# A change to a kernel

A Trainium2 kernel in raw Bass for eight cores. Each change is traced through the code before it is run; then its result is given, and at the end why.

## The inputs

From the reference program:

~~~python
kernel_name = 'mk_cond_resid_d2_seqx_r4_aa43ab'
_drawn_inputs = setup_inputs
def setup_inputs(seed: int=0):
    np.random.seed(seed)
    _w = jnp.asarray
    def _rec_inputs():
        import jax
        import jax.numpy as jnp
        _rk = jax.random.key(seed)
        x = -0.000125 + 0.9999 * jax.random.normal(jax.random.fold_in(_rk, 1), (4, 512, 256), jnp.float32)
        _lenS = 512 - jax.random.randint(jax.random.fold_in(_rk, 7), (4,), 0, max(1, 512 // 4) + 1, jnp.int32)
        _lenS2 = 512 - jax.random.randint(jax.random.fold_in(_rk, 8), (4,), 0, max(1, 512 // 4) + 1, jnp.int32)
        cond_1024 = -0.00493535 + 1.00056 * jax.random.normal(jax.random.fold_in(_rk, 11), (4, 256), jnp.float32)
        return (x, cond_1024)
    x, cond_1024 = _rec_inputs()
    def _L0_cond_setup():
        import jax, jax.numpy as jnp
        import numpy as np
        N, T, D, H = (64, 128, 256, 256)
        key = jax.random.key(seed)
        k1, k2, k3, k4 = jax.random.split(key, 4)
        x = jax.random.normal(k1, (N, T, D), dtype=jnp.float32)
        h0 = jax.random.normal(k2, (N, H), dtype=jnp.float32)
        Wx = jax.random.normal(k3, (D, H), dtype=jnp.float32) / jnp.sqrt(jnp.float32(D))
        Wh = jax.random.normal(k4, (H, H), dtype=jnp.float32) / jnp.sqrt(jnp.float32(H))
        b = jnp.zeros((H,), dtype=jnp.float32)
        return {'x': x, 'h0': h0, 'Wx': Wx, 'Wh': Wh, 'b': b}
    _L0_cond_all = _L0_cond_setup()
    _L0_cond_in = {k: v for k, v in _L0_cond_all.items() if k in ('Wx', 'Wh', 'b')}
    del _L0_cond_all
    def _L1_cond_setup():
        import jax, jax.numpy as jnp
        import numpy as np
        LATENT = 256
        key = jax.random.key(seed)
        k1, k2, k3, k4 = jax.random.split(key, 4)
        B, T, D = (64, 128, LATENT)
        h_t = jax.random.normal(k1, (B, D), dtype=jnp.float32)
        z = jax.random.normal(k2, (B, T, D), dtype=jnp.float32)
        bound = 1.0 / np.sqrt(2 * D)
        W = jax.random.uniform(k3, (D, 2 * D), minval=-bound, maxval=bound, dtype=jnp.float32)
        b = jax.random.uniform(k4, (D,), minval=-bound, maxval=bound, dtype=jnp.float32)
        alpha = jnp.full((D,), 0.1, dtype=jnp.float32)
        return {'h_t': h_t, 'z': z, 'W': W, 'b': b, 'alpha': alpha}
    _L1_cond_all = _L1_cond_setup()
    _L1_cond_in = {k: v for k, v in _L1_cond_all.items() if k in ('W', 'b', 'alpha')}
    del _L1_cond_all
    return {'x': x, 'cond_1024': cond_1024, 'L0_cond_Wx': _L0_cond_in['Wx'], 'L0_cond_Wh': _L0_cond_in['Wh'], 'L0_cond_b': _L0_cond_in['b'], 'L1_cond_W': _L1_cond_in['W'], 'L1_cond_b': _L1_cond_in['b'], 'L1_cond_alpha': _L1_cond_in['alpha']}
def setup_inputs(seed=0):
    import zlib
    import numpy as np
    out = dict(_drawn_inputs(seed))
    spreads = {'L0_cond_b': (0.0, 0.1), 'L1_cond_alpha': (0.10000000149011612, 0.6)}
    factors = {'L1_cond_b': 22.538}
    for name, (base, spread) in spreads.items():
        noise = np.random.default_rng([zlib.crc32(name.encode()), seed]).standard_normal(out[name].shape)
        drawn = base * np.exp(spread * noise) if base else spread * noise
        out[name] = jnp.asarray(drawn.astype(out[name].dtype))
    for name, factor in factors.items():
        out[name] = (out[name] * factor).astype(out[name].dtype)
    return out
~~~

## The kernel

This version passes the check below. Lines that stand in the diff are not repeated here, as marked.

~~~python
import numpy as np
import concourse.bass as bass
from concourse import mybir
from contextlib import ExitStack
BATCH, TIME, D = 4, 512, 256
# ... lines 6 to 25 stand in the diff
    ACT = mybir.ActivationFunctionType
    ctx = ExitStack()
# ... lines 28 to 35 stand in the diff
        wh_sb = sb("wh_sb", [P, NC, D])
# ... lines 37 to 82 stand in the diff
        rest_loaded = sem("rest_loaded")
        w1z_loaded = sem("w1z_loaded")
        w1h_loaded = sem("w1h_loaded")
        idle_ready = sem("idle_ready")
        cleared = sem("cleared")
        begun = sem("begun")
        leak_made = sem("leak_made")
# ... lines 90 to 108 stand in the diff
        stored = sem("stored")
        checked = sem("checked")
        compared = sem("compared")
        counted = sem("counted")
        pe_told, act_told, sp_told = sem("pe_told"), sem("act_told"), sem("sp_told")
        sp_knows = sem("sp_knows")
        block = ctx.enter_context(nc.Block())
        def if_again(engine):
            return engine.If(engine.value_load(again[0:1, 0:1]) != 0)
        @block.sync
        def _(sp):
            def store(first):
                for begin, end in zip((0,) + STORE_ENDS, STORE_ENDS):
                    sp.wait_ge(out_added, first + end)
                    sp.dma_start(out[:, begin:end], out_cols[:, begin:end]).then_inc(stored, DMA_INC)
            sp.dma_start(wx_sb[:, :, :], wx).then_inc(x_loaded, DMA_INC)
# ... lines 125 to 133 stand in the diff
                sp.sem_inc(sp_knows, 1)
                store(STEPS)
                sp.wait_ge(stored, 2 * len(STORE_ENDS) * DMA_INC)
            sp.wait_ge(stored, len(STORE_ENDS) * DMA_INC)
        @block.gpsimd
# ... lines 139 to 241 stand in the diff
                        count_agreed()
                        pe.wait_ge(pe_told, 1)
                        pe.sem_inc(pe_told, -1)
                sweep(last=True)
# ... lines 246 to 390 stand in the diff
                    step = nc.vector.tensor_tensor(agreeing[:, part], apart[:, part], apart[:, part], ALU.mult)
                else:
                    step = nc.vector.tensor_scalar(apart[:, part], agreeing[:, part], AGREE * AGREE, 1.0, ALU.is_le, ALU.mult)
# ... lines 394 to 400 stand in the diff
                dve.sem_inc(counted, -1)
                nc.vector.tensor_scalar(again[:, :], count[0:1, 0:1], float(2 * D * (CHUNKS - 1)), 1.0, ALU.not_equal, ALU.mult).then_inc(checked, 1)
                dve.wait_ge(checked, 2 * COMPARING + 1)
# ... lines 404 to 460 stand in the diff
    out = nc.dram_tensor("out_dram", _SHAPES["x"], mybir.dt.float32, kind="ExternalOutput").ap()
    two_recurrences(nc, *ins, out)
    return nc
def kernel(x, cond_1024, L0_cond_Wx, L0_cond_Wh, L0_cond_b, L1_cond_W, L1_cond_b, L1_cond_alpha):
# ... lines 465 to 489 stand in the diff
~~~

## The check

Each version is built for the chip and then run in the instruction-level simulator with its race detector on. The run must end, and the outputs must be finite and agree with the reference within bounds. A version can fail by a data race, a semaphore race, a deadlock, NaN or inf, wrong values, a read of memory that it has not written, or a refusal by the build. The simulator fills memory that was never written with NaN and refuses most reads of bytes that still belong to an earlier tile.

## Change 1, to the kernel above

~~~diff
--- before.py
+++ after.py
@@ -6,20 +6,21 @@
 CORES = 8
 P = 128
 QUAD = 32
-NJ = P // QUAD
 NC = D // P
-FQ = D // NJ
-CHUNKS = QUAD
+CHUNKS = 64
 STEPS = TIME // CHUNKS
 LAG = 2
-SWEEPS = 4
+AHEAD = 3
+SWEEPS = 5
 AGREE = 2.0 ** -17
-FIRST = LAG + 2
-STORE_ENDS = 4, 8, 12, 15, 16
-RING = 4
+FIRST = AHEAD + 1
+STORE_ENDS = 2, 4, 6, 7, 8
 BANK = 512
 BURST = 7
 DMA_INC = 16
+WARM0 = AHEAD + LAG - 1
+def place(k):
+    return (k + AHEAD) % STEPS
 def two_recurrences(nc, x, wx, wh, w1h, w1z, vectors, out):
     fp32 = mybir.dt.float32
     ALU = mybir.AluOpType
@@ -28,8 +29,8 @@
     with ctx:
         def sb(name, shape, dtype=fp32):
             return ctx.enter_context(nc.sbuf_tensor(name, shape, dtype))
-        def pb(name):
-            return ctx.enter_context(nc.psum_tensor(name, [P, BANK], fp32))
+        def pb(name, banks=1):
+            return ctx.enter_context(nc.psum_tensor(name, [P, BANK] if banks == 1 else [P, banks, BANK], fp32))
         def sem(name):
             return ctx.enter_context(nc.semaphore(name))
         wx_sb = sb("wx_sb", [P, NC, D])
@@ -37,46 +38,48 @@
         w1h_sb = sb("w1h_sb", [P, NC, D])
         w1z_sb = sb("w1z_sb", [P, NC, D])
         x_cols = sb("x_cols", [P, STEPS, NC, CHUNKS])
-        vectors_sb = sb("vectors_sb", [P, 2 * FQ + 3 * NC])
-        bias0_rows = vectors_sb[:, 0:FQ]
-        bias1_rows = vectors_sb[:, FQ:2 * FQ]
-        bias0_cols, alpha_cols, cond_cols = (vectors_sb[:, 2 * FQ + i * NC:2 * FQ + (i + 1) * NC] for i in range(3))
+        vectors_sb = sb("vectors_sb", [P, 4 * NC])
+        bias0_cols, bias1_cols, alpha_cols, cond_cols = (vectors_sb[:, i * NC:(i + 1) * NC] for i in range(4))
         idle = sb("idle", [P, BANK], mybir.dt.bfloat16)
         warm = sb("warm", [P, 1])
         ones = sb("ones", [P, 1])
-        leak = sb("leak", [P, NC, CHUNKS])
-        xw_rows = sb("xw_rows", [P, STEPS, FQ])
+        leak = sb("leak", [P, NC])
+        leak_steps = sb("leak_steps", [P, NC])
+        xw = sb("xw", [P, STEPS, NC, CHUNKS])
         starts0 = sb("starts0", [P, NC, CHUNKS + 1])
         starts1 = sb("starts1", [P, NC, CHUNKS])
-        before0 = sb("before0", [P, NC, CHUNKS + 1])
+        before0 = sb("before0", [P, NC, CHUNKS])
         before1 = sb("before1", [P, NC, CHUNKS])
-        leak_steps = sb("leak_steps", [P, NC])
+        ends0 = sb("ends0", [P, NC, CHUNKS])
+        h0 = sb("h0", [P, STEPS - 1, NC, CHUNKS])
+        h1 = sb("h1", [P, STEPS, NC, CHUNKS])
+        z = sb("z", [P, STEPS, NC, CHUNKS])
+        gate = sb("gate", [P, NC, CHUNKS])
+        gated = sb("gated", [P, 2, NC, CHUNKS])
         squares = sb("squares", [P, 2, NC, CHUNKS])
         slopes = sb("slopes", [P, NC, CHUNKS])
         sloped = sb("sloped", [P, NC, CHUNKS])
         moves = sb("moves", [P, NC, CHUNKS])
-        h0 = sb("h0", [P, RING, NC, CHUNKS])
-        h1 = sb("h1", [P, STEPS, NC, CHUNKS])
-        zero_z = sb("zero_z", [P, STEPS, NC, CHUNKS, 2])
-        gate_leak = sb("gate_leak", [P, NC, CHUNKS, 2])
-        pre0 = sb("pre0", [P, FQ])
         out_cols = sb("out_cols", [P, STEPS, NC, CHUNKS])
         apart = sb("apart", [P, 2 * NC, CHUNKS - 1])
         agreeing = sb("agreeing", [P, 2 * NC, CHUNKS - 1])
         agreed = sb("agreed", [P, 1])
         again = sb("again", [1, 1], mybir.dt.int32)
         acc0 = pb("acc0")
-        acc1 = [pb(f"acc1_{i}") for i in range(2)]
-        pre1 = [pb(f"pre1_{c}") for c in range(NC)]
-        mixed = [pb(f"mixed_{c}") for c in range(NC)]
+        acc1 = [pb(f"acc1_{i}", NC) for i in range(2)]
+        mixed = pb("mixed", NC)
         xw_bank = pb("xw_bank")
         count = xw_bank
         def start0(k):
-            return starts0[:, :, 0:CHUNKS] if k == 0 else h0[:, (k - 1) % RING, :, :]
-        def end0(k):
-            return starts0[:, :, 1:CHUNKS + 1] if k == STEPS - 1 else h0[:, k % RING, :, :]
+            return starts0[:, :, 0:CHUNKS] if k == 0 else h0[:, k - 1, :, :]
+        def end0(k, last=False):
+            if k < STEPS - 1:
+                return h0[:, k, :, :]
+            return ends0[:, :, :] if last else starts0[:, :, 1:CHUNKS + 1]
         def start1(k):
-            return starts1[:, :, 0:CHUNKS] if k == 0 else h1[:, k - 1, :, :]
+            return starts1[:, :, :] if k == 0 else h1[:, k - 1, :, :]
+        def sum0(t):
+            return acc0[:, (t % 2) * D // 2:(t % 2 + 1) * D // 2]
         x_loaded = sem("x_loaded")
         vectors_loaded = sem("vectors_loaded")
         wh_loaded = sem("wh_loaded")
@@ -90,19 +93,15 @@
         x_multiplied = sem("x_multiplied")
         xw_ready = sem("xw_ready")
         seeded0 = sem("seeded0")
-        seeded1 = sem("seeded1")
         summed0 = sem("summed0")
         summed1 = sem("summed1")
-        turned0 = sem("turned0")
-        turned1 = sem("turned1")
         z_ready = sem("z_ready")
+        h0_known = sem("h0_known")
         h1_ready = sem("h1_ready")
-        h0_known = sem("h0_known")
-        h1_known = sem("h1_known")
-        leak_ready = sem("leak_ready")
+        h1_last = sem("h1_last")
         gate_ready = sem("gate_ready")
+        gated_ready = sem("gated_ready")
         mixed_ready = sem("mixed_ready")
-        h1_last = sem("h1_last")
         squared = sem("squared")
         slope_steps = sem("slope_steps")
         out_added = sem("out_added")
@@ -125,9 +124,9 @@
             sp.dma_start(x_cols[:, 0:FIRST], x[:, 0:FIRST]).then_inc(x_loaded, DMA_INC)
             sp.dma_start(vectors_sb[:, :], vectors).then_inc(vectors_loaded, DMA_INC)
             sp.dma_start(wh_sb[:, :, :], wh).then_inc(wh_loaded, DMA_INC)
+            sp.dma_start(x_cols[:, FIRST:STEPS], x[:, FIRST:STEPS]).then_inc(rest_loaded, DMA_INC)
             sp.dma_start(w1z_sb[:, :, :], w1z).then_inc(w1z_loaded, DMA_INC)
             sp.dma_start(w1h_sb[:, :, :], w1h).then_inc(w1h_loaded, DMA_INC)
-            sp.dma_start(x_cols[:, FIRST:STEPS], x[:, FIRST:STEPS]).then_inc(rest_loaded, DMA_INC)
             store(0)
             sp.wait_ge(sp_told, 1)
             with if_again(sp):
@@ -139,103 +138,95 @@
         def _(pool):
             pool.memset(idle[:, :], 0.0).then_inc(idle_ready, 1)
             pool.memset(ones[:, :], 1.0).then_inc(cleared, 1)
-            pool.memset(h1[:, STEPS - 1], 0.0).then_inc(cleared, 1)
-            pool.memset(squares[:, 0], 0.0).then_inc(squared, 1)
-            pool.memset(zero_z[:, :, :, :, :], 0.0).then_inc(cleared, 1)
         @block.tensor
         def _(pe):
-            def product(bank, cols, w, c, j, to=0, start=False):
-                return nc.tensor.matmul(bank[QUAD * j:QUAD * (j + 1), to:to + FQ], cols, w[:, c, FQ * j:FQ * (j + 1)],
-                                        start=start, stop=False, skip_group_check=True)
-            def multiply_x0():
-                for c in range(NC):
-                    for j in range(NJ):
-                        product(acc0, x_cols[:, 0, c, :], wx_sb, c, j, start=c == 0)
-            def multiply_x(bank, first, steps):
-                for i in range(steps):
+            def product(out, rows, w, c, o, start=False):
+                for j in range(P // QUAD):
+                    last = nc.tensor.matmul(out[QUAD * j:QUAD * (j + 1)], w[:, c, o * P + QUAD * j:o * P + QUAD * (j + 1)], rows,
+                                            start=start, stop=False, skip_group_check=True)
+                return last
+            def multiply_x(bank, k, steps):
+                for o in range(NC):
                     for c in range(NC):
-                        for j in range(NJ):
-                            last = product(bank, x_cols[:, (first + i) % STEPS, c, :], wx_sb, c, j, i * FQ, start=i == c == 0)
+                        last = product(bank[:, o * steps * CHUNKS:(o + 1) * steps * CHUNKS].rearrange("p (k r) -> p k r", r=CHUNKS),
+                                       x_cols[:, place(k):place(k) + steps, c, :], wx_sb, c, o, start=o == c == 0)
                 last.then_inc(x_multiplied, 1)
-            def multiply_z(u):
-                for c in range(NC):
-                    for j in range(NJ):
-                        product(acc1[u % 2], zero_z[:, u % STEPS, c, :, 1], w1z_sb, c, j)
             def recur0(t, seeds):
-                if seeds:
-                    pe.wait_ge(seeded0, seeds)
-                for c in range(NC):
-                    for j in range(NJ):
-                        last = product(acc0, start0(t % STEPS)[:, c, :], wh_sb, c, j)
+                pe.wait_ge(seeded0, seeds)
+                for o in range(NC):
+                    for c in range(NC):
+                        last = product(sum0(t)[:, o * CHUNKS:(o + 1) * CHUNKS], start0(t % STEPS)[:, c, :], wh_sb, c, o)
                 last.then_inc(summed0, 1)
+            def multiply_z(u, last=False):
+                for o in range(NC):
+                    for c in range(NC):
+                        done = product(acc1[u % 2][:, o, 0:CHUNKS], z[:, u % STEPS, c, :], w1z_sb, c, o)
+                if last:
+                    done.then_inc(summed1, NC)
             def recur1(u):
                 for c in range(NC):
                     pe.wait_ge(h1_ready, NC * u + c + 1)
-                    for j in range(NJ):
-                        last = product(acc1[u % 2], start1(u)[:, c, :], w1h_sb, c, j)
-                        if u == 0 and c == NC - 1 and j == 0:
-                            last.then_inc(h1_known, 1)
-                last.then_inc(summed1, 1)
-            def keep_clock(u, times):
-                for _ in range(times):
-                    nc.tensor.matmul(acc1[u % 2][:, FQ:BANK], idle[:, 0:P], idle[:, FQ:BANK], start=False, stop=False, skip_group_check=True)
-            def sweep(first=False, last=False):
+                    for o in range(NC):
+                        done = product(acc1[u % 2][:, o, 0:CHUNKS], start1(u)[:, c, :], w1h_sb, c, o)
+                        if c == NC - 1:
+                            done.then_inc(summed1, 1)
+            def sweep(last=False):
                 for j in range(STEPS):
                     recur1(j)
-                    if not last:
+                    if not last or j + LAG < STEPS:
                         recur0(j + LAG, j + 1)
-                    multiplying = first and j + FIRST <= STEPS
-                    if multiplying:
-                        if j == 0:
-                            pe.wait_ge(rest_loaded, DMA_INC)
-                        multiply_x(xw_bank, j + FIRST, 1)
-                    pe.wait_ge(seeded1, j + 1)
-                    if not multiplying:
-                        keep_clock(j + 1, 2 if last else 1)
-                    if not last:
+                    if not last or j + 1 < STEPS:
                         pe.wait_ge(z_ready, j + 1)
-                    multiply_z(j + 1)
-                if not last:
-                    keep_clock(STEPS, 3)
+                        multiply_z(j + 1)
                 pe.sem_inc(h1_ready, -NC * STEPS)
-                pe.sem_inc(seeded1, -STEPS)
-                if not last:
-                    pe.sem_inc(seeded0, -STEPS)
-                    pe.sem_inc(z_ready, -STEPS)
+                pe.sem_inc(seeded0, -(STEPS - LAG if last else STEPS))
+                pe.sem_inc(z_ready, -(STEPS - 1 if last else STEPS))
             def count_agreed():
                 pe.wait_ge(compared, 1)
                 pe.sem_inc(compared, -1)
                 nc.tensor.matmul(count[0:1, 0:1], agreed[:, :], ones[:, :], start=True, stop=True).then_inc(counted, 1)
-            def fill(banks, times):
-                for i in range(times):
-                    nc.tensor.matmul(banks[i % 2][:, :], idle[:, 0:P], idle[:, :], start=True, stop=True, skip_group_check=True)
+            def fill(bank):
+                nc.tensor.matmul(bank, idle[:, 0:P], idle[:, :], start=True, stop=True, skip_group_check=True)
             pe.wait_ge(idle_ready, 1)
-            fill(acc1, BURST)
+            fill(acc0[:, :])
+            for u in range(2):
+                for o in range(NC):
+                    fill(acc1[u][:, o, :])
+            for _ in range(BURST - 5):
+                fill(xw_bank[:, :])
             pe.wait_ge(x_loaded, 2 * DMA_INC)
-            multiply_x0()
+            multiply_x(xw_bank, STEPS - 3, 1)
+            multiply_x(mixed[:, 0, :], STEPS - 2, 2)
             pe.wait_ge(wh_loaded, DMA_INC)
-            pe.wait_ge(begun, 3 + NC)
-            recur0(0, 0)
-            fill(mixed, 2)
-            multiply_x(pre1[0], 1, 1)
-            multiply_x(pre1[1], 2, FIRST - 2)
-            recur0(1, 1)
-            pe.sem_inc(seeded0, -1)
+            recur0(-2, 1)
+            pe.wait_ge(rest_loaded, DMA_INC)
+            multiply_x(mixed[:, 1, :], 0, 2)
+            recur0(-1, 2)
+            pe.wait_ge(xw_ready, 2)
+            multiply_x(xw_bank, 2, 2)
+            pe.wait_ge(begun, 3)
+            recur0(0, 3)
             pe.wait_ge(w1z_loaded, DMA_INC)
-            pe.wait_ge(seeded1, 1)
-            pe.sem_inc(seeded1, -1)
             pe.wait_ge(z_ready, 1)
-            pe.sem_inc(z_ready, -1)
+            multiply_z(-1, last=True)
+            recur0(1, 4)
+            pe.wait_ge(xw_ready, 4)
+            multiply_x(xw_bank, 4, 1)
+            pe.sem_inc(seeded0, -WARM0)
+            pe.wait_ge(z_ready, 2)
             multiply_z(0)
+            pe.sem_inc(z_ready, -2)
             pe.wait_ge(w1h_loaded, DMA_INC)
-            sweep(first=True)
-            with pe.Fori(0, SWEEPS - 2):
+            with pe.Fori(0, SWEEPS - 1):
                 sweep()
             sweep(last=True)
             count_agreed()
             pe.wait_ge(pe_told, 1)
             pe.sem_inc(pe_told, -1)
             with if_again(pe):
+                pe.wait_ge(z_ready, 1)
+                multiply_z(0)
+                pe.sem_inc(z_ready, -1)
                 with pe.Fori(0, CHUNKS):
                     with if_again(pe):
                         sweep()
@@ -246,145 +237,125 @@
         @block.scalar
         def _(act):
             def seed0(t):
-                nc.scalar.activation(acc0[:, 0:FQ], xw_rows[:, (t - 1) % STEPS, :], ACT.Copy).then_inc(seeded0, 1)
-            def seed1(u):
-                nc.scalar.activation(acc1[u % 2][:, 0:FQ], bias1_rows, ACT.Copy).then_inc(seeded1, 1)
-            def step0(t, n, first=False):
-                act.wait_ge(turned0, n + 1)
-                tanh = nc.scalar.activation(end0(t % STEPS), pre0[:, :].rearrange("p (c r) -> p c r", c=NC), ACT.Tanh)
-                if first and t + 1 < STEPS:
-                    act.wait_ge(xw_ready, t + 1)
-                seed0(t + 1)
-                return tanh
-            def sweep(first=False, last=False):
+                nc.scalar.activation(sum0(t), xw[:, t % STEPS, :, :].rearrange("p c r -> p (c r)"), ACT.Copy).then_inc(seeded0, 1)
+            def step0(t, n, last=False):
+                act.wait_ge(summed0, n)
+                nc.scalar.activation(end0(t % STEPS, last), sum0(t).rearrange("p (c r) -> p c r", c=NC), ACT.Tanh).then_inc(h0_known, 1)
+            def open_gate(u, c, n):
+                act.wait_ge(summed1, NC * n + c + 1)
+                nc.scalar.activation(gate[:, c, :], acc1[u % 2][:, c, 0:CHUNKS], ACT.Sigmoid).then_inc(gate_ready, 1)
+            def sweep(n, m, first=False, last=False):
                 for j in range(STEPS):
                     for c in range(NC):
-                        act.wait_ge(turned1, NC * j + c + 1)
-                        nc.scalar.activation(gate_leak[:, c, :, 0], pre1[c][:, 0:CHUNKS], ACT.Sigmoid).then_inc(gate_ready, 1)
+                        open_gate(j, c, n + j)
                     if not last:
-                        nc.scalar.activation(squares[:, (j + 1) % 2], h1[:, (j - 1) % STEPS, :, :], ACT.Square).then_inc(squared, 1)
+                        if first and j == 0:
+                            square = nc.scalar.activation(squares[:, j % 2, :, 0:CHUNKS - 1], starts1[:, :, 1:CHUNKS], ACT.Square)
+                        else:
+                            square = nc.scalar.activation(squares[:, j % 2], h1[:, (j - 1) % STEPS, :, :], ACT.Square)
+                        square.then_inc(squared, 1)
                     for c in range(NC):
-                        act.wait_ge(mixed_ready, NC * j + c + 1)
-                        nc.scalar.activation(h1[:, j, c, :], mixed[c][:, 0:2 * CHUNKS].rearrange("p (r two) -> p r two", two=2)[:, :, 1], ACT.Tanh)\
+                        act.wait_ge(mixed_ready, NC * (n + j) + c + 1)
+                        nc.scalar.activation(h1[:, j, c, :], mixed[:, c, 0:CHUNKS], ACT.Tanh)\
                             .then_inc(h1_last if j == STEPS - 1 else h1_ready, 1)
-                    if last:
-                        after = nc.scalar.activation(warm[:, :], ones[:, :], ACT.Copy)
-                    else:
-                        after = step0(j + LAG, j, first)
-                    after.then_inc(h1_known, 1)
-                    seed1(j + 2)
-                act.sem_inc(turned1, -NC * STEPS)
-                act.sem_inc(mixed_ready, -NC * STEPS)
-                if not last:
-                    act.sem_inc(turned0, -STEPS)
+                    t = j + LAG
+                    if not last or t < STEPS:
+                        step0(t, m + j + 1, last)
+                    if not last or t + 1 < STEPS:
+                        if first and t + 1 == 4:
+                            act.wait_ge(xw_ready, 5)
+                        seed0(t + 1)
             act.wait_ge(cleared, 1)
             nc.scalar.activation(warm[:, :], ones[:, :], ACT.Sigmoid)
             act.wait_ge(vectors_loaded, DMA_INC)
-            act.wait_ge(turned0, 1)
+            act.wait_ge(x_multiplied, 1)
             for c in range(NC):
-                nc.scalar.activation(end0(0)[:, c, :], pre0[:, c * CHUNKS:(c + 1) * CHUNKS], ACT.Tanh, bias=bias0_cols[:, c:c + 1]).then_inc(h0_known, 1)
-            seed1(0)
+                tanh = nc.scalar.activation(h0[:, STEPS - AHEAD, c, :], xw_bank[:, c * CHUNKS:(c + 1) * CHUNKS], ACT.Tanh, bias=bias0_cols[:, c:c + 1])
+            tanh.then_inc(h0_known, 1)
             act.wait_ge(xw_ready, 1)
+            seed0(-2)
+            step0(-2, 1)
+            seed0(-1)
+            step0(-1, 2)
+            act.wait_ge(xw_ready, 3)
+            seed0(0)
+            step0(0, 3)
             seed0(1)
-            seed1(1)
-            step0(1, 1, first=True).then_inc(h1_known, 1)
-            act.sem_inc(turned0, -LAG)
-            sweep(first=True)
-            with act.Fori(0, SWEEPS - 2):
-                sweep()
-            sweep(last=True)
+            for c in range(NC):
+                open_gate(-1, c, 0)
+            for c in range(NC):
+                act.wait_ge(mixed_ready, c + 1)
+                nc.scalar.activation(starts1[:, c, 1:CHUNKS], mixed[:, c, 0:CHUNKS - 1], ACT.Tanh).then_inc(h1_ready, 1)
+            step0(1, 4)
+            act.wait_ge(xw_ready, 4)
+            seed0(2)
+            for s in range(SWEEPS):
+                sweep(1 + STEPS * s, WARM0 + STEPS * s, first=s == 0, last=s == SWEEPS - 1)
             act.wait_ge(act_told, 1)
             act.sem_inc(act_told, -1)
             with if_again(act):
+                act.sem_inc(summed1, -NC * (1 + STEPS * SWEEPS))
+                act.sem_inc(mixed_ready, -NC * (1 + STEPS * SWEEPS))
+                act.sem_inc(summed0, -(WARM0 + STEPS * SWEEPS - LAG))
+                nc.scalar.activation(warm[:, :], ones[:, :], ACT.Copy).then_inc(h0_known, 1)
+                seed0(LAG)
                 with act.Fori(0, CHUNKS):
                     with if_again(act):
-                        sweep()
+                        sweep(0, 0)
+                        act.sem_inc(summed1, -NC * STEPS)
+                        act.sem_inc(mixed_ready, -NC * STEPS)
+                        act.sem_inc(summed0, -STEPS)
                         act.wait_ge(act_told, 1)
                         act.sem_inc(act_told, -1)
-                sweep(last=True)
+                sweep(0, 0, last=True)
         @block.vector
         def _(dve):
             COMPARING = 3
-            def add_bias0(bank, first, steps, n):
-                dve.wait_ge(x_multiplied, n + 1)
-                nc.vector.tensor_tensor(xw_rows[:, first - 1:first - 1 + steps, :], bank[:, 0:steps * FQ].rearrange("p (k f) -> p k f", f=FQ),
-                                        bias0_rows.unsqueeze(1).broadcast_to([P, steps, FQ]), ALU.add).then_inc(xw_ready, 1)
-            def turn0(n):
-                dve.wait_ge(summed0, n + 1)
-                nc.vector.transpose(pre0[:, :], acc0[:, 0:FQ]).then_inc(turned0, 1)
-            def add_z(t):
-                k = t % STEPS
-                nc.vector.tensor_tensor(zero_z[:, k, :, :, 1], x_cols[:, k, :, :], end0(k), ALU.add).then_inc(z_ready, 1)
+            def add_bias0(bank, k, steps, n):
+                dve.wait_ge(x_multiplied, n)
+                for o in range(NC):
+                    added = nc.vector.tensor_scalar(xw[:, k:k + steps, o, :],
+                                                    bank[:, o * steps * CHUNKS:(o + 1) * steps * CHUNKS].rearrange("p (k r) -> p k r", r=CHUNKS),
+                                                    bias0_cols[:, o:o + 1], None, ALU.add)
+                added.then_inc(xw_ready, 1)
+            def seed1(u):
+                nc.vector.tensor_copy(acc1[u % 2][:, :, 0:CHUNKS], bias1_cols.unsqueeze(2).broadcast_to([P, NC, CHUNKS]))
+            def add_z(u, known, last=False):
+                k = u % STEPS
+                dve.wait_ge(h0_known, known)
+                nc.vector.tensor_tensor(z[:, k, :, :], x_cols[:, place(k), :, :], end0(k, last), ALU.add).then_inc(z_ready, 1)
             def add_out(k):
-                nc.vector.tensor_tensor(out_cols[:, k, :, :], zero_z[:, k, :, :, 1], h1[:, k, :, :], ALU.add).then_inc(out_added, 1)
-            def add_slope(j):
-                dve.wait_ge(squared, j + 1)
+                nc.vector.tensor_tensor(out_cols[:, k, :, :], z[:, k, :, :], h1[:, k, :, :], ALU.add).then_inc(out_added, 1)
+            def mix(u, n):
+                for c in range(NC):
+                    dve.wait_ge(gate_ready, NC * n + c + 1)
+                    nc.vector.tensor_tensor(gated[:, u % 2, c, :], gate[:, c, :], z[:, u % STEPS, c, :], ALU.mult).then_inc(gated_ready, 1)
+                for c in range(NC):
+                    dve.wait_ge(gated_ready, NC * n + c + 1)
+                    nc.vector.scalar_tensor_tensor(mixed[:, c, 0:CHUNKS], start1(u)[:, c, :], leak[:, c:c + 1], gated[:, u % 2, c, :], ALU.mult, ALU.add)\
+                        .then_inc(mixed_ready, 1)
+            def add_slope(j, n):
+                dve.wait_ge(squared, n + j + 1)
                 so_far = leak_steps[:, :].unsqueeze(2).broadcast_to([P, NC, CHUNKS - 1]) if j == 0 else slopes[:, :, 1:CHUNKS]
                 step = nc.vector.scalar_tensor_tensor(slopes[:, :, 1:CHUNKS], squares[:, j % 2, :, 0:CHUNKS - 1], 1.0, so_far, ALU.subtract, ALU.mult)
                 if j == STEPS - 1:
                     step.then_inc(slope_steps, 1)
-            def slope_starts():
-                dve.wait_ge(slope_steps, 1)
+            def next_starts1(s):
+                done = s * (NC + 2)
+                dve.wait_ge(slope_steps, done + 1)
                 nc.vector.tensor_tensor(sloped[:, :, 1:CHUNKS], slopes[:, :, 1:CHUNKS], starts1[:, :, 0:CHUNKS - 1], ALU.mult).then_inc(slope_steps, 1)
-            def next_starts1():
+                dve.wait_ge(slope_steps, done + 2)
                 for c in range(NC):
-                    dve.wait_ge(h1_last, c + 1)
-                    if c == 0:
-                        dve.wait_ge(slope_steps, 2)
+                    dve.wait_ge(h1_last, s * NC + c + 1)
                     nc.vector.tensor_tensor(moves[:, c, 1:CHUNKS], h1[:, STEPS - 1, c, 0:CHUNKS - 1], sloped[:, c, 1:CHUNKS], ALU.subtract)\
                         .then_inc(slope_steps, 1)
                 for c in range(NC):
-                    dve.wait_ge(slope_steps, 3 + c)
+                    dve.wait_ge(slope_steps, done + 3 + c)
                     nc.vector.tensor_tensor_scan(starts1[:, c, :], slopes[:, c, :], moves[:, c, :], 0.0, ALU.mult, ALU.add).then_inc(h1_ready, 1)
-                dve.sem_inc(slope_steps, -(NC + 2))
-                dve.sem_inc(h1_last, -NC)
-            def sweep(first=False, last=False):
-                for j in range(STEPS):
-                    dve.wait_ge(h1_known, j + 2)
-                    nc.vector.tensor_tensor(gate_leak[:, :, :, 1], leak[:, :, :], start1(j), ALU.mult).then_inc(leak_ready, 1)
-                    dve.wait_ge(summed1, j + 1)
-                    for c in range(NC):
-                        nc.vector.transpose(pre1[c][:, 0:CHUNKS], acc1[j % 2][:, c * CHUNKS:(c + 1) * CHUNKS]).then_inc(turned1, 1)
-                    dve.wait_ge(leak_ready, j + 1)
-                    if not last:
-                        add_z(j + LAG - 1)
-                        if j == STEPS - 1:
-                            add_slope(j)
-                    elif j >= 1:
-                        add_out(j - 1)
-                    for c in range(NC):
-                        dve.wait_ge(gate_ready, NC * j + c + 1)
-                        nc.vector.tensor_tensor_scan(mixed[c][:, 0:2 * CHUNKS], zero_z[:, j, c, :, :].rearrange("p r two -> p (r two)"),
-                                                     gate_leak[:, c, :, :].rearrange("p r two -> p (r two)"), 0.0, ALU.mult, ALU.add)\
-                            .then_inc(mixed_ready, 1)
-                    if not last:
-                        if j == STEPS - 1:
-                            slope_starts()
-                        turn0(j)
-                        if first and j + FIRST <= STEPS:
-                            add_bias0(xw_bank, j + FIRST, 1, j + 2)
-                        if j < STEPS - 1:
-                            add_slope(j)
-                        if j == STEPS // 2:
-                            nc.vector.tensor_copy(before0[:, :, :], starts0[:, :, :])
-                            nc.vector.tensor_copy(before1[:, :, :], starts1[:, :, :])
-                    elif 2 <= j < 2 + COMPARING:
-                        compare_step(0, j - 2)
-                if not last:
-                    next_starts1()
-                dve.sem_inc(h1_known, -(STEPS + 1))
-                dve.sem_inc(summed1, -STEPS)
-                dve.sem_inc(leak_ready, -STEPS)
-                dve.sem_inc(gate_ready, -NC * STEPS)
-                if not last:
-                    dve.sem_inc(summed0, -STEPS)
-                    dve.sem_inc(squared, -STEPS)
-            def compare_step(layer, i, started=None, ended=None):
+            def compare_step(layer, i, n, started=None, ended=None):
                 part = slice(layer * NC, (layer + 1) * NC)
-                if layer == 0:
-                    started, ended = before0[:, :, 1:CHUNKS], starts0[:, :, 1:CHUNKS]
-                if i:
-                    dve.wait_ge(checked, layer * COMPARING + i)
+                if n:
+                    dve.wait_ge(checked, n)
                 if i == 0:
                     step = nc.vector.tensor_tensor(apart[:, part], started, ended, ALU.subtract)
                 elif i == 1:
@@ -394,7 +365,7 @@
                 step.then_inc(checked, 1)
             def compare(started1, ended1):
                 for i in range(COMPARING):
-                    compare_step(1, i, started1, ended1)
+                    compare_step(1, i, COMPARING + i, started1, ended1)
                 dve.wait_ge(checked, 2 * COMPARING)
                 nc.vector.tensor_reduce(agreed[:, :], apart[:, :].rearrange("p c r -> p (c r)"), mybir.AxisListType.X, ALU.add).then_inc(compared, 1)
                 dve.wait_ge(counted, 1)
@@ -404,57 +375,83 @@
                 dve.sem_inc(checked, -(2 * COMPARING + 1))
                 dve.sem_inc(pe_told, 1)
                 dve.sem_inc(act_told, 1)
-            dve.memset(starts0[:, :, :], 0.0).then_inc(begun, 1)
-            dve.memset(starts1[:, :, :], 0.0).then_inc(begun, 1)
-            dve.memset(slopes[:, :, :], 0.0).then_inc(begun, 1)
+            def sweep(n, m, s, last=False, keep=False):
+                for j in range(STEPS):
+                    if not last or j + 1 < STEPS:
+                        seed1(j + 1)
+                        add_z(j + 1, m + j + 1, last)
+                    mix(j, n + j)
+                    if not last:
+                        add_slope(j, s * STEPS)
+                        if keep and j == STEPS // 2:
+                            nc.vector.tensor_copy(before0[:, :, :], starts0[:, :, 0:CHUNKS])
+                            nc.vector.tensor_copy(before1[:, :, :], starts1[:, :, :])
+                    elif j >= 1:
+                        add_out(j - 1)
+                    if last and not keep and j >= STEPS - LAG:
+                        for i in range(COMPARING) if j == STEPS - 1 else ():
+                            compare_step(0, i, i, starts0[:, :, 1:CHUNKS], ends0[:, :, 0:CHUNKS - 1])
+                if not last:
+                    next_starts1(s)
+            dve.memset(slopes[:, :, :], 0.0).then_inc(leak_made, 1)
             dve.wait_ge(vectors_loaded, DMA_INC)
-            dve.wait_ge(begun, 3)
+            for starts in starts0, starts1, moves:
+                nc.vector.tensor_copy(starts[:, :, 0], cond_cols).then_inc(begun, 1)
+            nc.vector.tensor_scalar(leak[:, :], alpha_cols, -1.0, 1.0, ALU.mult, ALU.add).then_inc(leak_made, 1)
+            dve.wait_ge(leak_made, 2)
+            nc.vector.tensor_scalar(leak_steps[:, :], leak[:, :], 0.0, 1.0, ALU.max, ALU.min).then_inc(leak_made, 1)
+            for power in range(STEPS.bit_length() - 1):
+                dve.wait_ge(leak_made, 3 + power)
+                nc.vector.tensor_tensor(leak_steps[:, :], leak_steps[:, :], leak_steps[:, :], ALU.mult).then_inc(leak_made, 1)
+            add_bias0(mixed[:, 0, :], STEPS - 2, 2, 2)
+            dve.wait_ge(h0_known, 1)
+            add_bias0(xw_bank, STEPS - 3, 1, 1)
+            add_bias0(mixed[:, 1, :], 0, 2, 3)
+            seed1(-1)
+            add_bias0(xw_bank, 2, 2, 4)
+            add_z(-1, 3)
+            seed1(0)
+            add_z(0, 4)
             for c in range(NC):
-                nc.vector.tensor_copy(starts0[:, c, 0:1], cond_cols[:, c:c + 1]).then_inc(begun, 1)
-                nc.vector.tensor_copy(moves[:, c, 0:1], cond_cols[:, c:c + 1])
-            for c in range(NC):
-                nc.vector.tensor_copy(starts1[:, c, 0:1], cond_cols[:, c:c + 1]).then_inc(h1_ready, 1)
-            for c in range(NC):
-                nc.vector.tensor_scalar(leak[:, c, :], alpha_cols[:, c:c + 1].to_broadcast([P, CHUNKS]), -1.0, 1.0, ALU.mult, ALU.add)\
-                    .then_inc(leak_made, 1)
-            dve.wait_ge(leak_made, NC)
-            nc.vector.tensor_scalar(leak_steps[:, :], leak[:, :, 0], 0.0, 1.0, ALU.max, ALU.min).then_inc(leak_made, 1)
-            for power in range(STEPS.bit_length() - 1):
-                dve.wait_ge(leak_made, NC + 1 + power)
-                nc.vector.tensor_tensor(leak_steps[:, :], leak_steps[:, :], leak_steps[:, :], ALU.mult).then_inc(leak_made, 1)
-            turn0(0)
-            dve.wait_ge(cleared, 3)
-            dve.wait_ge(h0_known, NC)
-            add_bias0(pre1[0], 1, 1, 0)
-            add_z(0)
-            add_bias0(pre1[1], 2, FIRST - 2, 1)
-            turn0(1)
-            dve.sem_inc(summed0, -LAG)
-            dve.wait_ge(leak_made, NC + STEPS.bit_length())
-            sweep(first=True)
-            with dve.Fori(0, SWEEPS - 2):
-                sweep()
-            sweep(last=True)
-            dve.wait_ge(h1_last, NC)
+                dve.wait_ge(gate_ready, c + 1)
+                nc.vector.tensor_tensor(mixed[:, c, 0:CHUNKS], gate[:, c, :], z[:, STEPS - 1, c, :], ALU.mult).then_inc(mixed_ready, 1)
+            add_bias0(xw_bank, 4, 1, 5)
+            dve.wait_ge(leak_made, 2 + STEPS.bit_length())
+            for s in range(SWEEPS):
+                sweep(1 + STEPS * s, WARM0 + STEPS * s, s, last=s == SWEEPS - 1)
+            dve.wait_ge(h1_last, NC * SWEEPS)
             add_out(STEPS - 1)
-            dve.sem_inc(h1_last, -NC)
             compare(starts1[:, :, 1:CHUNKS], h1[:, STEPS - 1, :, 0:CHUNKS - 1])
             dve.sem_inc(sp_told, 1)
             with if_again(dve):
                 dve.wait_ge(sp_knows, 1)
+                dve.sem_inc(gate_ready, -NC * (1 + STEPS * SWEEPS))
+                dve.sem_inc(gated_ready, -NC * STEPS * SWEEPS)
+                dve.sem_inc(h0_known, -(AHEAD + STEPS * SWEEPS))
+                dve.sem_inc(squared, -STEPS * (SWEEPS - 1))
+                dve.sem_inc(slope_steps, -(NC + 2) * (SWEEPS - 1))
+                dve.sem_inc(h1_last, -NC * SWEEPS)
                 nc.vector.memset(leak_steps[:, :], 0.0).then_inc(h1_ready, NC)
+                seed1(0)
+                nc.vector.tensor_copy(before0[:, :, :], starts0[:, :, 0:CHUNKS]).then_inc(z_ready, 1)
                 with dve.Fori(0, CHUNKS):
                     with if_again(dve):
-                        sweep()
+                        sweep(0, 0, 0, keep=True)
+                        dve.sem_inc(gate_ready, -NC * STEPS)
+                        dve.sem_inc(gated_ready, -NC * STEPS)
+                        dve.sem_inc(h0_known, -STEPS)
+                        dve.sem_inc(squared, -STEPS)
+                        dve.sem_inc(slope_steps, -(NC + 2))
+                        dve.sem_inc(h1_last, -NC)
                         for i in range(COMPARING):
-                            compare_step(0, i)
+                            compare_step(0, i, i, before0[:, :, 1:CHUNKS], starts0[:, :, 1:CHUNKS])
                         compare(before1[:, :, 1:CHUNKS], h1[:, STEPS - 1, :, 0:CHUNKS - 1])
                 dve.wait_ge(stored, len(STORE_ENDS) * DMA_INC)
-                sweep(last=True)
+                sweep(0, 0, 0, last=True, keep=True)
                 dve.wait_ge(h1_last, NC)
                 add_out(STEPS - 1)
 _SHAPES = {
-    "x": [P, STEPS, NC, CHUNKS], "wx": [P, NC, D], "wh": [P, NC, D], "w1h": [P, NC, D], "w1z": [P, NC, D], "vectors": [P, 2 * FQ + 3 * NC],
+    "x": [P, STEPS, NC, CHUNKS], "wx": [P, NC, D], "wh": [P, NC, D], "w1h": [P, NC, D], "w1z": [P, NC, D], "vectors": [P, 4 * NC],
 }
 def build_program(nc):
     ins = [nc.dram_tensor(f"{name}_dram", shape, mybir.dt.float32, kind="ExternalInput").ap() for name, shape in _SHAPES.items()]
@@ -465,25 +462,23 @@
     from concourse import bacc
     from concourse.bass_utils import run_bass_kernel_spmd
     def units(a):
-        return np.ascontiguousarray(np.moveaxis(np.asarray(a).reshape(NJ, NC, QUAD, -1), 1, 2).reshape(P, NC, -1))
-    def rows(b):
-        return np.repeat(np.asarray(b).reshape(NJ, FQ), QUAD, axis=0)
+        return np.ascontiguousarray(np.moveaxis(np.asarray(a).reshape(NC, P, -1), 0, 1))
     def cols(b):
         return units(b)[:, :, 0]
     w1 = np.asarray(L1_cond_W)
     shared = {
         "wx_dram": units(L0_cond_Wx), "wh_dram": units(L0_cond_Wh), "w1h_dram": units(w1[:, :D].T), "w1z_dram": units(w1[:, D:].T),
     }
-    vectors = [rows(L0_cond_b), rows(L1_cond_b), cols(L0_cond_b), cols(L1_cond_alpha)]
+    vectors = [cols(L0_cond_b), cols(L1_cond_b), cols(L1_cond_alpha)]
     xs, conds = np.asarray(x), np.asarray(cond_1024)
     maps = []
     for core in range(CORES):
         b = core % BATCH
-        chunks = xs[b].reshape(CHUNKS, STEPS, NJ, NC, QUAD)
+        chunks = np.roll(xs[b].reshape(CHUNKS, STEPS, NC, P), AHEAD, axis=1)
         maps.append(shared | {
-            "x_dram": np.ascontiguousarray(chunks.transpose(2, 4, 1, 3, 0).reshape(_SHAPES["x"])),
+            "x_dram": np.ascontiguousarray(chunks.transpose(3, 1, 2, 0)),
             "vectors_dram": np.concatenate(vectors + [cols(conds[b])], axis=1),
         })
     res = run_bass_kernel_spmd(build_program(bacc.Bacc("TRN2", target_bir_lowering=False, num_devices=1)), maps, core_ids=list(range(CORES)))
     got = np.stack([res.results[b]["out_dram"] for b in range(BATCH)])
-    return np.ascontiguousarray(got.reshape(BATCH, NJ, QUAD, STEPS, NC, CHUNKS).transpose(0, 5, 3, 1, 4, 2).reshape(BATCH, TIME, D))
+    return np.ascontiguousarray(got.reshape(BATCH, P, STEPS, NC, CHUNKS).transpose(0, 4, 2, 3, 1).reshape(BATCH, TIME, D))
~~~

### Trace

1. Hunks in order.
 - Constants: CHUNKS 64, so STEPS 8. AHEAD 3, SWEEPS 5, FIRST 4, STORE_ENDS to 8, WARM0 4, `place`.
 - `pb` takes banks. `vectors_sb` holds four column pairs. New `xw`, `z`, `gate`, `gated`, `ends0`; `h0` has 7 slots. acc1 and mixed have two banks each.
 - `seeded1`, `turned0/1`, `h1_known`, `leak_ready` go; `gated_ready` comes.
 - SP: the rest of x loads earlier. Pool: three memsets removed.
 - PE: stationary weights, a new warm-up, sweeps by Fori.
 - ACT and DVE: cumulative counts, sweeps unrolled; `seed1` moves to DVE; `mix` replaces the scans.
 - Host: layouts, and a roll by AHEAD.

2. PSUM space: acc0 1, acc1 2×2, mixed 2, xw_bank 1, which is 8 banks of 2 KiB, exactly the 16 KiB. SBUF holds tens of KiB per partition, far below the limit.

3. Layout. Rolled x has `rolled[(k+3)%8] = x[k]`, and `place(k)` inverts it. The warm-up products take k=5 (place 0), 6–7 (1–2), 0–1 (3–4), 2–3 (5–6) and 4 (7): all eight, with no slice crossing the wrap. Places 0–3 come with `x_loaded`; place 4 is first read after `pe.wait_ge(rest_loaded, DMA_INC)`. The output transpose (0,4,2,3,1) gives batch, chunk, step, NC, P. Consistent.

4. Accumulate bits. Does each matmul without start add to its seed? Fills with start=True cover all 512 columns of acc0 and the four acc1 banks; the other two go to xw_bank. No later start touches acc0 or acc1. The Trainium skill's PSUM page says engine writes leave the bits alone and a matmul without `first_mm` adds where they are set, so seeds by ACT and DVE are added to. In `multiply_x` the start at o=c=0 clears each quadrant once, so o=1 overwrites and c=1 adds. Correct.

5. Warm-up on the shared banks. `x_multiplied` goes 1 (xw_bank), 2 (mixed 0), 3 (mixed 1), 4 and 5 (xw_bank). ACT reads xw_bank after 1. Can DVE read that bank at the same time? `dve.wait_ge(h0_known, 1)` stands before its read, and that increment sits on ACT's second tanh. PE rewrites xw_bank after `xw_ready` 2, and again after 4. `xw_ready` is 1 for k=6,7; 2 for 5; 3 for 0,1; 4 for 2,3; 5 for 4. Seeds -2 and -1 need 1, seeds 0 and 1 need 3, seeds 2 and 3 need 4, and `t + 1 == 4` waits for 5. Every seed finds its bytes.

6. Does the warm-up deadlock? recur0(-2) needs seed0(-2), which needs `xw_ready` 1 from mixed 0, multiplied earlier. DVE's third bias waits for `x_multiplied` 3, which PE reaches after recur0(-2). recur0(0) needs `xw_ready` 3 and `begun` 3; DVE gives three begun increments. multiply_z(-1) needs add_z(-1), which needs `h0_known` 3, step0(-1). seed0(1) precedes `open_gate(-1)` on ACT, so recur0(1) is free. The chain runs through.

7. Layer 0 counts. Warm seeds -2..1 make 4, removed by `-WARM0`; seed0(2) makes 1, met by recur0(2, 1). Each full sweep uses eight and leaves one for the next. The last sweep has the leftover plus j=0..4, six, equal to STEPS-LAG. `summed0` is 4 before sweep 0; step0(2) waits for 5. `h0_known` is t+4 after step0(t); add_z(1) waits for 5. At the end 5+32+6 = 43, and the last add_z waits for 36+7 = 43. Both match.

8. acc0 holds both halves in one bank: can ACT seed while PE writes? seed0(t+1) follows step0(t), which waits for recur0(t); recur0(t+1) waits for that seed. They alternate.

9. acc1. `seed1(j+1)` writes acc1[(j+1)%2] in trip j. ACT last read those banks in open_gate(j-1), whose `gate_ready` DVE waited for in mix(j-1). PE's multiply_z(j+1) waits for `z_ready`, raised by add_z behind seed1 on the same strict FIFO queue. In `recur1`, `summed1` rises at o=0 while PE still writes o=1: separate banks, so ACT may read bank 0. Counts: multiply_z(-1) adds 2; sweep trip 0 waits for 3 and 4. The middle trip j=4 of sweep 2 has n=17, n+j=21, waits for 43 and 44; prior increments are 2+2·20 = 42. Agrees.

10. `mix`: `gated` is written, then read by the same engine. The Trainium skill's VectorE page says the drain does not make such a read safe; `dve.wait_ge(gated_ready, NC * n + c + 1)` closes it. z[j] was written a trip earlier, and `gate_ready` implies that PE already consumed it. h1[j-1] precedes that gate on ACT. Both tensor inputs are SBUF from partition 0; PSUM output is fp32, legal. ACT's read of mixed at j precedes its gate at j+1, so DVE's next write cannot collide with it.

11. Slopes chain without their own increment for j<7: is add_slope(j) reading in flight? Between two of them lies a `gated_ready` wait on later DVE work, so the earlier one has finished. `slope_steps` rises 1+1+2 = 4 per sweep, matching done = 4s. squares[j%2] is reused two trips later, after a z_ready-to-summed1 chain behind add_slope(j-2). In trip 0 of sweep 0 only columns 0–62 are written, and only those are read.

12. Are the removed memsets missed? h1's last step is first read after its tanh, because the first square takes starts1. starts0 columns 1–64 come from step0(-1), column 0 from cond. slopes is wholly cleared; moves column 0 is cond; columns 1–63 come from `next_starts1`. `leak_made` ends at 2+1+3 = 6, the waited 2+4. Nothing is unwritten.

13. Sweep bookkeeping. `h1_ready`: 2 plus 7·2 = 16, removed each sweep. `z_ready`: 2 removed, then 8, last 7. `h1_last`: 10 at the end, waited as NC·SWEEPS. Agreement: 128·4·63 = 32256 = 2·256·63.

14. The repeat path: removals 82, 80, 43, 32, 16, 10 on DVE and 82, 82, 42 on ACT equal the totals reached. It redoes t=2.. from the same starts0, and z[0] is still held, so it stays coherent.

15. Accuracy: starts0 has depth 3+4·8 = 35 steps. With tanh at input variance near 1.5 a factor near 0.63 per step gives about 1e-7, below 2^-17. Layer 1 has one more corrected sweep, and the repeat covers failure to agree.

16. Weighing: no fault has been found. The riskiest access is DVE's `seed1` into banks that ACT reads and PE fills; the `gate_ready` wait of the previous mix and `z_ready` close it. The remaining doubt is convergence and unseen builder limits. The forecast is a pass.

Verdict before the run: it passes the check (chance of passing: 85 in 100).

### Result

The version deadlocked.

~~~text
DeadlockException: Deadlock detected!
simulate(): machine quiescent with 64 timeline(s) still parked — deadlock:
  core 0 I-1960: parked on SemWait { wait: SyncWait { sync_type: semaphore, id: 121, ant_name: Some("mixed_ready"), wait_mode: sem_ge_imm, wait_value: Some(3), wait_reg: None }, receive_overhead_ns: 8 }
  core 0 I-2678: parked on SemWait { wait: SyncWait { sync_type: semaphore, id: 120, ant_name: Some("gated_ready"), wait_mode: sem_ge_imm, wait_value: Some(3), wait_reg: None }, receive_overhead_ns: 7 }
[cut]
~~~

## Trying a fix

The excerpt, cut after two parked entries, shows `gated_ready` waiting for 3 and `mixed_ready` for 3. In sweep 0 `mix(0, 1)` is called, since n is `1 + STEPS * s`. Its two products raise `gated_ready` from 0 to 2, yet `dve.wait_ge(gated_ready, NC * n + c + 1)` asks for 2 + 0 + 1 = 3. The warm-up products write `mixed` directly and raise only `mixed_ready`, to 2, so the offset suits `gate_ready` and `mixed_ready` but not `gated_ready`. DVE parks before the first scaled sum; ACT then parks at its first `mixed_ready` wait of the sweep, also 3. The added `gated_ready` wait set it off. The repair must give that wait its own count, NC·(STEPS·s + j). The removal `-NC * STEPS * SWEEPS` already assumes this total, so correcting the wait is preferable to adding a warm-up increment.

~~~diff
--- before.py
+++ after.py
@@ -327,10 +327,10 @@
             def add_out(k):
                 nc.vector.tensor_tensor(out_cols[:, k, :, :], z[:, k, :, :], h1[:, k, :, :], ALU.add).then_inc(out_added, 1)
-            def mix(u, n):
+            def mix(u, n, mixes):
                 for c in range(NC):
                     dve.wait_ge(gate_ready, NC * n + c + 1)
                     nc.vector.tensor_tensor(gated[:, u % 2, c, :], gate[:, c, :], z[:, u % STEPS, c, :], ALU.mult).then_inc(gated_ready, 1)
                 for c in range(NC):
-                    dve.wait_ge(gated_ready, NC * n + c + 1)
+                    dve.wait_ge(gated_ready, NC * mixes + c + 1)
                     nc.vector.scalar_tensor_tensor(mixed[:, c, 0:CHUNKS], start1(u)[:, c, :], leak[:, c:c + 1], gated[:, u % 2, c, :], ALU.mult, ALU.add)\
                         .then_inc(mixed_ready, 1)
@@ -381,5 +381,5 @@
                         seed1(j + 1)
                         add_z(j + 1, m + j + 1, last)
-                    mix(j, n + j)
+                    mix(j, n + j, s * STEPS + j)
                     if not last:
                         add_slope(j, s * STEPS)
~~~

Sweep 0 now waits for 1 and 2, and trip j of sweep s for 2·(8s + j) + 1 and + 2, which the products just issued supply. The last wait is 80, the amount the repeat path removes; there s is 0 after each removal, so the same formula fits. The other counts keep their warm-up offset. What remains is a race or a convergence shortfall hidden behind the early stop, since no full sweep has run yet; a pass is likely. Chance of passing: 80 in 100.

The patched version passed the check.

The run confirms that no wait starves on the executed path and that no detector objects; the patched version was not run on a chip, and the pass does not show whether the repeat path ran. The patch cures the fault: only the wait value changes, every trip still waits for its own products, and no order or overlap is given up. In the printed lines, no other wait counts warm-up increments that its semaphore lacks.

## Why change 1 failed

A wait needs an increment that can still come; the code and the message carry that here, and the Trainium skill's hang page names an unsatisfiable semaphore wait as a usual cause. Before the change the vector sweep reset its counts, so `NC * j + c + 1` counted from zero, and `gated_ready` did not exist. A chip would be harmed too: it would hang (not run).

The trace in hindsight. Step 10 quoted the failing line and took it as proof of order without counting the semaphore. Step 9 counted `summed1` with its warm-up offset of 2; the same count was not made for `gated_ready`. The printed reset lines show the difference: `-NC * (1 + STEPS * SWEEPS)` for `gate_ready`, 82, against `-NC * STEPS * SWEEPS` for `gated_ready`, 80.

Step 14 met both totals and called them equal to what is reached without asking why they differ; with 80 increments the last `gated_ready` wait would have asked for 82.

Step 11 rested on the same wait, which is not met in the failing version. With the wait corrected in the patched version, its order of the slopes holds. Step 9's middle-trip numbers are right.

To carry over. When a change makes semaphore counts cumulative and shares one base count between several semaphores, list each semaphore's increments before the loop, add those that can come before its first wait in the loop is met, and compare that wait with the sum. Where the reset totals of two such semaphores differ, find where the difference arises: if it arises before the loop, they cannot share a base where both wait, by the same formula, for the same increments of a trip.
